# A change to a kernel

A Trainium2 kernel in raw Bass. Each change is traced through the code before it is run; then its result is given, and at the end why.

## The inputs

From the reference program:

~~~python
kernel_name = 'mk_decoder_preln_d2_seqx_r8_51af06'
~~~

The reference program's inputs, by name, type and shape:

~~~text
x: float32 [32, 128, 128]
ctx_1024: float32 [32, 128, 128]
itok_S_0_31: int32 [128]
L0_attn_W_DQ: float32 [64, 8]
L0_attn_W_UQ: float32 [8, 64]
L0_attn_W_DKV: float32 [128, 8]
L0_attn_W_UKV: float32 [16, 128]
L0_attn_W_QR: float32 [64, 8]
L0_attn_W_KR: float32 [64, 8]
L0_attn_W_O: float32 [8, 8]
L0_attn_q_norm_w: float32 [8]
L0_attn_k_norm_w: float32 [8]
L0_xattn_Wq: float32 [128, 128]
L0_xattn_Wkv: float32 [128, 16]
L0_xattn_Wc: float32 [128, 128]
L0_ffn_wf: float32 [128, 128]
L0_ffn_uf: float32 [128, 128]
L0_ffn_bf: float32 [128]
L0_ffn_wi: float32 [128, 128]
L0_ffn_ui: float32 [128, 128]
L0_ffn_bi: float32 [128]
L0_ffn_wc: float32 [128, 128]
L0_ffn_uc: float32 [128, 128]
L0_ffn_bc: float32 [128]
L0_ffn_wo: float32 [128, 128]
L0_ffn_uo: float32 [128, 128]
L0_ffn_bo: float32 [128]
L0_ffn_in_c: float32 [128]
L1_attn_Wq: float32 [128, 128]
L1_attn_bq: float32 [128]
L1_attn_Wk: float32 [128, 128]
L1_attn_bk: float32 [128]
L1_attn_Wv: float32 [128, 128]
L1_attn_bv: float32 [128]
L1_attn_Wp: float32 [128, 128]
L1_attn_bp: float32 [128]
L1_attn_Wo: float32 [128, 128]
L1_attn_bo: float32 [128]
L1_attn_u: float32 [1, 16, 1, 8]
L1_attn_v: float32 [1, 16, 1, 8]
L1_ffn_w_gate: float32 [16, 128]
L1_ffn_w1_e: float32 [16, 64, 128]
L1_ffn_w3_e: float32 [16, 64, 128]
L1_ffn_w2_e: float32 [16, 128, 64]
L1_ffn_w1_s: float32 [128, 128]
L1_ffn_w3_s: float32 [128, 128]
L1_ffn_w2_s: float32 [128, 128]
~~~

## The kernel

This version passes the check below. Parts that the changes do not touch are left out, as marked.

~~~python
from contextlib import ExitStack
import concourse.bass as bass
from concourse import mybir
F32 = mybir.dt.float32
BF16 = mybir.dt.bfloat16
I32 = mybir.dt.int32
ALU = mybir.AluOpType
ACT = mybir.ActivationFunctionType
AX = mybir.AxisListType
NB, S, D = 32, 128, 128
H, HD = 16, 8
R, PT = 4, 4
# ... lines 13 to 23 left out
C_ID, C_CAUSAL, C_HEAD, C_REP, C_SIN = 0, 128, 256, 272, 400
# ... lines 25 to 30 left out
def wait(eng, sem, count):
    if isinstance(count, int) and count <= 0:
        return
    eng.wait_ge(sem, count)
# ... lines 35 to 64 left out
def decoder(nc, t, out):
    with ExitStack() as ctx:
# ... lines 67 to 72 left out
        ident = consts[:, C_ID:C_ID + 128]
        identb = sb("identb", [128, 128], BF16)
        causal4 = sb("causal4", [128, PT, 128], BF16)
        psum = ctx.enter_context(nc.psum_tensor("psum", [128, 8, 512], F32))
        bank = [psum[:, i, :] for i in range(8)]
        quads = [b.rearrange("s (p k) -> s p k", p=PT) for b in bank]
# ... lines 79 to 84 left out
        xn = sb("xn", [S, 1, D])
        xnT = sb("xnT", [D, S])
# ... lines 87 to 120 left out
        KEYS = 192
# ... lines 122 to 125 left out
        w_cx = sb("w_cx", [D, D])
# ... lines 127 to 129 left out
        key_top = sb("key_top", [128, KEYS], BF16)
        key_rest = sb("key_rest", [128, KEYS])
        kstack = sb("kstack", [128, 4, KEYS], BF16)
# ... lines 133 to 212 left out
        [A.proj, A.sq, A.ms, A.mse, A.rr, A.qn, A.qtop, A.kn1, A.kn2, A.kn, A.ktop, A.split, A.hs, A.v,
         A.qT_ps, A.qT, A.kT_ps, A.kT, A.s, A.mx, A.nm, A.again_ps, A.again, A.s2, A.p, A.o, A.on,
         A.x] = sems(
            "a", "proj sq ms mse rr qn qtop kn1 kn2 kn ktop split hs v qT_ps qT kT_ps kT s mx nm again_ps again s2 p o "
            "on x")
        norm = sems("norm", "stats aggr var rstd xn xnT_ps xnT")
        def share_norm(q, base):
            q.base = base
            q.stats, q.aggr, q.var, q.rstd, q.xn, q.xnT_ps, q.xnT = norm
# ... lines 222 to 224 left out
            q.first = first
            q.oT, q.oT_ps, q.rec = way_back
        share_back(A, 0)
        A.weights, A.out_free, A.attn_free = A.p, A.on, A.x
        A.max_bank, A.score_bank, A.out_bank = bank[0:2], bank[2:4], bank[4]
        A.ln_bank, A.proj_bank, A.head_bank, A.key_bank = bank[5], bank[5], bank[6], bank[7]
        A.again_bank = A.head_bank
        A.shared_v, A.stacked = None, True
        B = Phase()
        [B.proj, B.q, B.kv, B.split, B.ks, B.vT_ps, B.v, B.qT_ps, B.qT, B.s, B.mx, B.nm, B.again_ps, B.again,
         B.s2, B.s2b, B.p, B.pb, B.o, B.on, B.aT_ps, B.aT, B.y, B.x] = sems(
            "b", "proj q kv split ks vT_ps v qT_ps qT s mx nm again_ps again s2 s2b p pb o on aT_ps aT y "
            "x")
        share_norm(B, NB)
        share_back(B, NB)
# ... lines 240 to 246 stand in the diff
        [C.g, C.g2, C.f, C.c, C.keep, C.fresh, C.cell, C.zero_cell, C.scaled, C.padded, C.z, C.h, C.hT_ps, C.x] = sems(
            "c", "g g2 f c keep fresh cell zero_cell scaled padded z h hT_ps x")
        share_norm(C, 2 * NB)
        C.ln_bank = bank[2]
        STEP_GROUPS = NB // 4
        C.two_bank, C.third_bank = bank[0:2], bank[3:5]
        C.h_bank, C.hT_bank = bank[0:2], bank[3:5]
        P = Phase()
        [P.proj, P.q, P.split, P.v, P.bias, P.qT_ps, P.qT, P.kT_ps, P.kT,
         P.e, P.es, P.s, P.add, P.less, P.p, P.pT_ps, P.o, P.on, P.aT_ps, P.aT,
         P.y, P.x, P.bqs, P.zeroed, P.pos, P.shift, P.padded, P.parts] = sems(
            "d", "proj q split v bias qT_ps qT kT_ps kT e es s add less p pT_ps o "
            "on aT_ps aT y x bqs zeroed pos shift padded parts")
        P.skewed, P.placed = sems("d_skewed", "0 1 2 3"), sems("d_placed", "0 1 2 3")
        share_norm(P, 2 * NB + NB // 4)
# ... lines 262 to 268 left out
        P.prob_bank, P.out_bank, P.ln_bank, P.pos_bank, P.head_bank = bank[2:4], bank[4], bank[5], bank[6], bank[7]
        P.shared_v, P.stacked = None, True
        P.attn_space, P.y_space = P.ln_bank[:, 128:128 + S], P.ln_bank[:, 256:256 + D]
# ... lines 272 to 280 left out
        E.ln_bank = bank[5]
        E.y_bank = bank[0:2]
        def ln_group_first(dve, q, g):
            prev = g + q.base
# ... lines 285 to 288 left out
        def ln_group_second(dve, q, g, par):
            prev = g + q.base
            wait(dve, q.stats, prev + 1)
            wait(dve, q.xn, prev - 1)
# ... lines 293 to 303 left out
        def ln_group_rstd(pool, q, g):
            wait(pool, q.var, q.base + g + 1)
            wait(pool, q.xn, q.base + g - 1)
            pool.tensor_tensor(out=rstd4[:, at(4 * g, 4)], in0=vareps4[:, at(4 * g, 4)], in1=minus_half[:, 0:4], op=ALU.pow).then_inc(q.rstd, 1)
        def ln_group_apply(dve, q, g, par):
            wait(dve, q.rstd, q.base + g + 1)
            wait(dve, q.xnT_ps, q.base + g)
# ... lines 311 to 313 left out
            last.then_inc(q.xn, 1)
# ... lines 315 to 339 left out
        def turn_group(pe, q, n):
            wait(pe, q.xn, q.base + n + 1)
            wait(pe, q.xnT, q.base + n)
            for k in range(4):
                last = pe.transpose(q.ln_bank[:, k * S:(k + 1) * S], xn4[:, k, :], ident)
            last.then_inc(q.xnT_ps, 1)
# ... lines 346 to 350 left out
        F.h1_bank, F.h3_bank = bank[0:2], bank[2:4]
        F.combine_bank, F.y_bank, F.ln_bank, F.gate_bank = bank[4], bank[5], bank[6], bank[7]
# ... lines 353 to 359 left out
        def ln_stats(dve, q, b, prev):
            prev = prev + q.base
            wait(dve, q.aggr, prev)
            dve.bn_stats(stats[:, :], X[:, at(b), :]).then_inc(q.stats, 1)
            wait(dve, q.stats, prev + 1)
            wait(dve, q.xn, prev)
            wait(dve, q.var, prev)
            dve.memset(carrier[0:1, :], 0.0)
            dve.bn_aggr(meanvar[:, :], stats[:, :]).then_inc(q.aggr, 1)
            wait(dve, q.aggr, prev + 1)
            wait(dve, q.rstd, prev)
            dve.tensor_scalar(vareps[:, :], meanvar[:, 1:2], LN_EPS, None, ALU.add).then_inc(q.var, 1)
        def turn_xn(pe, q, n, free, free_count):
            wait(pe, q.xn, q.base + n + 1)
            wait(pe, free, free_count)
            pe.transpose(q.ln_bank[:, 0:S], xn[:, 0, :], ident).then_inc(q.xnT_ps, 1)
        def save_xnT(act, q, n, dst, free, free_count):
            wait(act, q.xnT_ps, q.base + n + 1)
            wait(act, free, free_count)
            act.activation(dst, q.ln_bank[:, 0:S], ACT.Copy).then_inc(q.xnT, 1)
# ... lines 380 to 399 left out
        def first_part(act, which, slots, src, sem):
            n = slots[0][1]
            act.activation(part_slots(which, slots, 0), src.unsqueeze(2).broadcast_to([S, H, n, HD]), ACT.Copy).then_inc(sem, 1)
# ... lines 403 to 411 left out
        def turn_stack(pe, q, which, sem, to=None):
            turned = (q.head_bank if to is None else to).bitcast(BF16).rearrange("k (t s) -> k t s", s=S)
# ... lines 414 to 416 left out
        def save_stack(act, q, ps, sem, dst, n, free=None, free_count=0):
# ... lines 418 to 420 left out
            act.activation(dst.rearrange("k t s -> k (t s)"), q.head_bank.bitcast(BF16), ACT.Copy).then_inc(sem, 1)
# ... lines 422 to 426 left out
        def turn_attn(pe, q, n):
            wait(pe, q.on, n + 1)
            wait(pe, q.aT, n)
            pe.transpose(q.attn_space, attn[:, 0, :, :].rearrange("s h d -> s (h d)"), ident).then_inc(q.aT_ps, 1)
        def save_attnT(act, q, n):
            wait(act, q.aT_ps, n + 1)
            wait(act, q.y, n)
            act.activation(attnT[:, :], q.attn_space, ACT.Copy).then_inc(q.aT, 1)
        def output(pe, q, n, weights):
            wait(pe, q.aT, n + 1)
            wait(pe, q.x, n)
            pe.matmul(q.y_space, attnT[:, :], weights, start=True, stop=True).then_inc(q.y, 1)
        def residual_y(dve, q, n):
            wait(dve, q.y, n + 1)
            dve.tensor_tensor(X[:, at(n), :], X[:, at(n), :], q.y_space.unsqueeze(1), ALU.add)\
               .then_inc(q.x, 1)
        def ln_rstd(pool, q, n):
            wait(pool, q.var, q.base + n + 1)
            wait(pool, q.xn, q.base + n)
            pool.tensor_tensor(out=rstd[:, :], in0=vareps[:, :], in1=minus_half[:, 0:1], op=ALU.pow).then_inc(q.rstd, 1)
        def ln_apply(dve, q, b, n):
            wait(dve, q.rstd, q.base + n + 1)
            wait(dve, q.xnT_ps, q.base + n)
            dve.tensor_scalar(xn[:, :, :], X[:, at(b), :], meanvar[:, 0:1], rstd[:, 0:1],
                              ALU.subtract, ALU.mult).then_inc(q.xn, 1)
        def row_max(dve, q, n, r):
# ... lines 453 to 459 left out
            dve.tensor_reduce(out, scores, AX.X, ALU.max, negate=True).then_inc(q.mx, 1)
        def exps(act, q, n, r):
            wait(act, q.mx, n * R + r + 1)
# ... lines 463 to 467 left out
        def turn_probs(pe, q, n, r):
            wait(pe, q.mixed, n * R + r + 1)
            wait(pe, q.pT, n * R + r - 1)
            for p in range(PT):
                last = pe.transpose(q.prob_bank[r % 2][:, p * S:(p + 1) * S], q.probs[:, r % 2, p, :], ident)
# ... lines 473 to 487 left out
        def save_outT(act, q, n):
            wait(act, q.o, (n + 1) * R)
            wait(act, q.oT_ps, q.first + n)
            act.activation(outT[:, :, :].rearrange("k r s -> k (r s)"), q.out_bank, ACT.Copy).then_inc(q.oT, 1)
        def turn_out(pe, q, n):
            wait(pe, q.oT, q.first + n + 1)
            for r in range(R):
                last = pe.transpose(q.out_bank[:, r * S:(r + 1) * S], outT[:, r, :], ident)
# ... lines 496 to 521 left out
        def _(sp):
# ... lines 523 to 530 left out
            for dst, src in [(w_qx[:, :], t["L0_xattn_Wq"]), (w_cx[:, :], t["L0_xattn_Wc"])]:
# ... lines 532 to 570 left out
            def shift_positions(n, four, left):
                par = four % 2
                later = not isinstance(n, int) or n > 0
                write_rows(n, par, 0)
                if later:
                    read_shifted(n - 1, 1 - par, 2)
                write_rows(n, par, 1)
                if later:
# ... lines 579 to 610 left out
        def _(pool):
# ... lines 612 to 643 left out
            def body(b, four, left):
# ... lines 645 to 652 left out
                if left >= 6:
                    ln_rstd(pool, A, b + 6)
            pool.wait_ge(k0.ones, 2)
            ln_rstd(pool, A, 0)
            ln_rstd(pool, A, 1)
            rms_rsqrt(0, 0, 0)
            rms_rsqrt(0, 0, 1)
            ln_rstd(pool, A, 2)
# ... lines 661 to 663 left out
            ln_rstd(pool, A, 3)
            rms_rsqrt(2, 0, 0)
            rms_rsqrt(2, 0, 1)
            ln_rstd(pool, A, 4)
            rms_rsqrt(3, 1, 0)
            rms_rsqrt(3, 1, 1)
            ln_rstd(pool, A, 5)
            body_quads(pool, body, tail=2)
            residual(NB - 1)
            def cross_attention():
                def key_top_1(n, par):
                    wait(pool, B.kv, n + 1)
                    wait(pool, B.ks, 4 * n)
                    pool.sem_inc(k0.carry, 1)
                    pool.tensor_copy(key_top[:, :], k3T[:, par, 0:KEYS]).then_inc(B.ks, 1)
# ... lines 679 to 682 left out
                def query_parts(n, par):
                    wait(pool, B.q, 2 * n + 2)
                    pool.sem_inc(k0.carry, 1)
                    pool.tensor_tensor(out=rest[:, :, :], in0=staged[:, par, :, :], in1=part_slots(par, LEFT_SLOTS, 0)[:, :, 0, :],
                                       op=ALU.subtract).then_inc(B.split, 1)
                    wait(pool, B.split, 3 * n + 1)
                    pool.sem_inc(k0.carry, 1)
                    twice = LEFT_SLOTS[1][1]
                    pool.tensor_copy(part_slots(par, LEFT_SLOTS, 1), rest[:, :, :].unsqueeze(2).broadcast_to([S, H, twice, HD]))\
                        .then_inc(B.split, 1)
                    wait(pool, B.split, 3 * n + 2)
                    pool.tensor_tensor(out=part_slots(par, LEFT_SLOTS, 2)[:, :, 0, :], in0=rest[:, :, :],
                                       in1=part_slots(par, LEFT_SLOTS, 1)[:, :, 0, :], op=ALU.subtract).then_inc(B.split, 1)
                def body(b, four, left):
                    par = four % 2
# ... lines 698 to 705 stand in the diff
                for n in range(2):
                    ln_rstd(pool, B, n)
                    query_parts(n, n)
# ... lines 709 to 714 stand in the diff
                pool.memset(parts3[:, :, :], 0.0).then_inc(F.zeroed, 1)
                body_quads(pool, body)
            cross_attention()
            def recurrence():
                pool.wait_ge(B.x, NB)
                ln_group_rstd(pool, C, 0)
                with pool.Fori(1, STEP_GROUPS) as g:
                    ln_group_rstd(pool, C, g)
            recurrence()
            def relative_attention():
                def output_bias(n):
                    wait(pool, P.xn, P.base + n + 1)
                    pool.tensor_tensor(out=X[:, at(n), :], in0=X[:, at(n), :], in1=bias_rows[:, 6:7, :], op=ALU.add)\
                        .then_inc(P.bias, 1)
                def split(n, which):
# ... lines 730 to 733 left out
                def body(b, par, left):
                    if left >= 3:
                        split(b + 3, Q)
                    if left >= 4:
                        ln_rstd(pool, P, b + 4)
# ... lines 739 to 745 left out
                for n in range(3):
                    ln_rstd(pool, P, n)
# ... lines 748 to 752 left out
                ln_rstd(pool, P, 3)
# ... lines 754 to 790 left out
        def _(dve):
            dve.wait_ge(ld.c, 16)
            dve.wait_ge(ld.w, LOADS)
            dve.tensor_copy(identb[:, :], ident).then_inc(k0.cast, 1)
# ... lines 795 to 801 left out
            dve.tensor_copy(avT[:, :], bank[0][0:HD, 0:HD]).then_inc(k0.fold, 1)
            dve.wait_ge(k0.fold, 3)
            dve.tensor_copy(small[:, 0:2, :], bank[1][0:HD, 0:2 * HD].rearrange("e (w d) -> e w d", w=2)).then_inc(k0.fold, 1)
            dve.tensor_tensor(small[:, 2, :], bank[1][0:HD, 2 * HD:3 * HD], qnws[0:HD, :], ALU.mult).then_inc(k0.fold, 1)
            dve.tensor_copy(small[:, 3, :], bank[1][0:HD, 3 * HD:4 * HD]).then_inc(k0.fold, 1)
            dve.wait_ge(k0.fold, 7)
            hmask = consts[:, C_HEAD:C_HEAD + H].unsqueeze(2).broadcast_to([128, H, HD])
            for w in range(4):
                dve.tensor_tensor(wblk[:, w, :, :],
                                  bank[2][:, w * HD:(w + 1) * HD].unsqueeze(1).broadcast_to([128, H, HD]),
# ... lines 812 to 844 left out
            def largest(n, par, r):
# ... lines 846 to 849 left out
                dve.tensor_reduce(rowmax[:, par, first:first + 2 * PT - 1:2], A.max_bank[r % 2].rearrange("s (p k) -> s p k", p=PT),
                                  AX.X, ALU.max, negate=True).then_inc(A.mx, 1)
            def place_max(n, par):
                top, low = stacks[:, par, :, MAX_SLOT:MAX_SLOT + 1], stacks[:, par, :, MAX_SLOT + 1:MAX_SLOT + 2]
                wait(dve, A.mx, (n + 1) * R)
# ... lines 855 to 858 left out
            def body(b, four, left):
# ... lines 860 to 869 left out
                if left >= 5:
                    ln_apply(dve, A, b + 5, b + 5)
# ... lines 872 to 882 left out
                if left >= 6:
                    ln_stats(dve, A, b + 6, b + 6)
# ... lines 885 to 893 left out
            ln_stats(dve, A, 0, 0)
            ln_apply(dve, A, 0, 0)
            ln_stats(dve, A, 1, 1)
            ln_apply(dve, A, 1, 1)
            rms_sum(0)
            ln_stats(dve, A, 2, 2)
            stack_head(0)
            rms_sum(1)
            ln_apply(dve, A, 2, 2)
            stack_head(1)
            ln_stats(dve, A, 3, 3)
# ... lines 905 to 907 left out
            ln_apply(dve, A, 3, 3)
# ... lines 909 to 911 left out
            ln_stats(dve, A, 4, 4)
            rms_sum(3)
            ln_apply(dve, A, 4, 4)
# ... lines 915 to 917 left out
            ln_stats(dve, A, 5, 5)
            body_quads(dve, body, tail=2)
            normalise(dve, A, NB - 1)
            def cross_attention():
                def key_rest_of(n, par):
                    wait(dve, B.ks, 4 * n + 1)
                    dve.scalar_tensor_tensor(out=key_rest[:, :], in0=key_top[:, :], scalar=consts[:, C_PARTS:C_PARTS + 1],
                                             in1=k3T[:, par, 0:KEYS], op0=ALU.mult, op1=ALU.add).then_inc(B.ks, 1)
# ... lines 926 to 931 left out
                def largest(n, par, r):
                    wait(dve, B.s, n * R + r + 1)
                    if r == 0:
                        wait(dve, B.nm, 2 * (n - 1))
                    dve.tensor_reduce(rowmax[:, par, PT * r:PT * r + PT].rearrange("s (h b) -> s b h", b=2), B.max_space,
                                      AX.X, ALU.max, negate=True).then_inc(B.mx, 1)
                def place_max(n, par):
                    top, low = stacks[:, par, :, MAX_SLOT:MAX_SLOT + 1], stacks[:, par, :, MAX_SLOT + 1:MAX_SLOT + 2]
                    wait(dve, B.mx, (n + 1) * R)
                    wait(dve, B.qT_ps, n + 1)
                    dve.tensor_copy(top, rowmax[:, par, :].unsqueeze(2)).then_inc(B.nm, 1)
                    wait(dve, B.nm, 2 * n + 1)
                    dve.tensor_tensor(low, rowmax[:, par, :].unsqueeze(2), top, ALU.subtract).then_inc(B.nm, 1)
                def body(b, four, left):
                    par = four % 2
                    later = not isinstance(b, int) or b > 0
                    if left >= 1:
# ... lines 949 to 969 stand in the diff
                dve.tensor_scalar(w_qx[:, :], w_qx[:, :], SCALE, None, ALU.mult).then_inc(k0.wqx, 1)
                dve.wait_ge(k0.kvzero, 1)
                for slots, cols in [(slice(0, USED // HD), w_kv[:, 0:HD]), (slice(USED // HD, USED // HD + 1), w_kv[:, HD:2 * HD])]:
                    n = slots.stop - slots.start
                    dve.tensor_copy(w_kvx[:, :, slots, :], cols.unsqueeze(1).unsqueeze(1).broadcast_to([D, 2, n, HD])).then_inc(k0.wqx, 1)
                dve.tensor_reduce(one_rows[:, :], ident.rearrange("s (a t) -> s a t", a=2)[:, :, MAX_SLOT:MAX_SLOT + 2], AX.XY, ALU.add)\
                   .then_inc(k0.wqx, 1)
                dve.wait_ge(A.x, NB)
                for n in range(2):
                    ln_stats(dve, B, n, n)
                    ln_apply(dve, B, n, n)
                    key_rest_of(n, n)
                    key_stack(n, n)
                ln_stats(dve, B, 2, 2)
                ln_apply(dve, B, 2, 2)
                for r in range(R):
# ... lines 986 to 991 stand in the diff
            cross_attention()
            def recurrence():
                def cell(s):
                    wait(dve, C.f, s + 1)
                    dve.scalar_tensor_tensor(out=keep[:, :], in0=gates[:, 0, :], scalar=1.0, in1=cell2[:, :],
                                             op0=ALU.add, op1=ALU.mult).then_inc(C.keep, 1)
                    wait(dve, C.c, s + 1)
                    dve.scalar_tensor_tensor(out=fresh[:, :], in0=gates[:, 1, :], scalar=1.0, in1=gates[:, 2, :],
                                             op0=ALU.add, op1=ALU.mult).then_inc(C.fresh, 1)
                    wait(dve, C.fresh, s + 1)
                    dve.scalar_tensor_tensor(out=cell2[:, :], in0=keep[:, :], scalar=0.5, in1=fresh[:, :],
                                             op0=ALU.mult, op1=ALU.add).then_inc(C.cell, 1)
                dve.wait_ge(ld.g, LOADS_C)
                dve.tensor_scalar(uc[:, 0:2, :], uc[:, 0:2, :], 0.25, None, ALU.mult).then_inc(C.scaled, 1)
# ... lines 1006 to 1008 left out
                dve.tensor_tensor(part_marks[:, 0:1], ident[0:3, 1:2], ident[0:3, 2:3], ALU.add).then_inc(C.scaled, 1)
                dve.tensor_scalar(bias3[:, 0:2, :], bias3[:, 0:2, :], 0.5, None, ALU.mult).then_inc(C.scaled, 1)
                dve.wait_ge(C.scaled, 6)
                dve.tensor_scalar(part_marks[:, 1:2], ident[0:3, 2:3], -1.0, None, ALU.mult).then_inc(C.scaled, 1)
# ... lines 1013 to 1102 left out
            def relative_attention():
# ... lines 1104 to 1107 left out
                def norm(n):
                    ln_stats(dve, P, n, n)
                    ln_apply(dve, P, n, n)
# ... lines 1111 to 1124 left out
                def body(b, par, left):
                    later = not isinstance(b, int) or b > 0
                    take_max(b, 1)
                    if left >= 4:
                        ln_stats(dve, P, b + 4, b + 4)
                    if later:
# ... lines 1131 to 1139 left out
                    if later:
                        residual_y(dve, P, b - 1)
                    if left >= 4:
                        ln_apply(dve, P, b + 4, b + 4)
# ... lines 1144 to 1163 left out
                residual_y(dve, P, NB - 1)
# ... lines 1165 to 1305 left out
        def _(act):
            def square_heads(n):
                wait(act, A.proj, n + 1)
                wait(act, A.ms, n)
                act.activation(squares[:, :, :].rearrange("s h d -> s (h d)"), A.proj_bank[:, 0:2 * D], ACT.Square).then_inc(A.sq, 1)
            def save_projected(n, four):
                wait(act, A.proj, n + 1)
# ... lines 1313 to 1315 left out
                act.activation(projected[:, four, :, :, :].rearrange("s w h d -> s (w h d)"), A.proj_bank, ACT.Copy).then_inc(A.hs, 1)
# ... lines 1317 to 1326 left out
            def save_keys(n, four):
                wait(act, A.kT_ps, n + 1)
                wait(act, A.s2, (n - 3) * R)
                act.activation(keysT[:, four, :, :].rearrange("k t s -> k (t s)"), A.key_bank.bitcast(BF16), ACT.Copy).then_inc(A.kT, 1)
            def save_again(n, par):
                wait(act, A.again_ps, n + 1)
                wait(act, A.s2, (n - 1) * R)
                act.activation(shiftedT[:, par, :, :].rearrange("k t s -> k (t s)"), A.again_bank.bitcast(BF16), ACT.Copy)                   .then_inc(A.again, 1)
# ... lines 1335 to 1338 left out
            def body(b, four, left):
# ... lines 1340 to 1352 left out
                if left >= 5:
                    save_xnT(act, A, b + 5, xnT[:, :], A.proj, b + 5)
# ... lines 1355 to 1360 left out
            def project_head(n):
                save_xnT(act, A, n, xnT[:, :], A.proj, n)
                square_heads(n)
                save_projected(n, n % 4)
            def stack_head(n):
                top_query(n, n)
                top_key(n)
                save_queries(n, n)
                save_keys(n, n)
            project_head(0)
            project_head(1)
            stack_head(0)
            project_head(2)
            stack_head(1)
            project_head(3)
            save_again(0, 0)
            project_head(4)
            top_query(2, 0)
            top_key(2)
# ... lines 1380 to 1385 stand in the diff
                    queries = B.ln_bank[:, 128:256].rearrange("s (h d) -> s h d", h=H)
                    act.activation(staged[:, par, :, :], queries, ACT.Copy).then_inc(B.q, 1)
                    wait(act, B.again_ps, n - 1)
                    first_part(act, par, LEFT_SLOTS, queries, B.q)
                def save_kv(n, par):
                    wait(act, B.proj, n + 1)
                    wait(act, B.ks, 4 * (n - 1))
                    wait(act, B.vT_ps, n - 1)
                    act.activation(k3T[:, par, :], B.ln_bank[:, 256:512], ACT.Identity, bias=one_rows[:, 0:1], scale=1.0).then_inc(B.kv, 1)
                def save_v(n, four):
                    wait(act, B.vT_ps, n + 1)
                    wait(act, B.o, (n - 3) * R)
                    act.activation(v8[:, four, 0, 0:HD], B.ln_bank[:, USED:USED + HD], ACT.Copy)
                    for half in range(2):
                        rows = slice(half * STACK, (half + 1) * STACK)
                        last = act.activation(v8[rows, four, 1 + half, 0:HD], B.ln_bank[rows, BOTH + USED:BOTH + USED + HD], ACT.Copy)
# ... lines 1402 to 1404 left out
                def save_again(n, par):
# ... lines 1406 to 1408 left out
                    act.activation(shiftedT[:, par, :, :].rearrange("k t s -> k (t s)"), B.ln_bank.bitcast(BF16), ACT.Copy)\
                       .then_inc(B.again, 1)
# ... lines 1411 to 1415 left out
                    wait(act, B.s2b, 2 * n + j + 1)
                    wait(act, B.o, n * R + 2 * j - 2)
                    act.activation(probs_sum[:, j, :, :].rearrange("k p s -> k (p s)"), B.sum_bank, ACT.Exp).then_inc(B.pb, 1)
                def body(b, four, left):
                    par = four % 2
                    later = not isinstance(b, int) or b > 0
                    if later:
                        save_outT(act, B, b - 1)
                    exps_turned(b, 0)
                    exps_turned(b, 1)
                    exps_sum(b, 0)
                    if left >= 2:
                        save_q(b + 2, par)
                        save_kv(b + 2, par)
                    if later:
# ... lines 1431 to 1436 stand in the diff
                    if left >= 2:
# ... lines 1438 to 1456 stand in the diff
            cross_attention()
            def recurrence():
                def activate(s, par):
                    wait(act, C.g, s + 1)
                    act.activation(gates[:, 0:2, :].rearrange("m g s -> m (g s)"), C.two_bank[par][:, 0:2 * S], ACT.Tanh).then_inc(C.f, 1)
                    wait(act, C.g2, s + 1)
                    act.activation(gates[:, 2, :], C.third_bank[par][:, 0:S], ACT.Tanh).then_inc(C.c, 1)
                act.wait_ge(B.x, NB)
                act.wait_ge(C.scaled, 2)
                def save_group(g):
                    wait(act, C.xnT_ps, C.base + g + 1)
                    act.activation(seqT[:, at(4 * g, 4), :], C.ln_bank.rearrange("d (b s) -> d b s", b=4), ACT.Copy).then_inc(C.xnT, 1)
                def body(g, left):
                    for k in range(4):
# ... lines 1471 to 1491 left out
            def relative_attention():
                def save_rows(n, par, r):
                    wait(act, P.e, n * R + r + 1)
                    wait(act, P.skewed[r], 16 * (n - 1))
                    act.activation(pos_rows[:, par, r * PT:(r + 1) * PT, 1:S + 1],
                                   P.pos_bank.rearrange("s (p k) -> s p k", p=PT), ACT.Copy).then_inc(P.es, 1)
                def stage(n, four):
                    wait(act, P.proj, n + 1)
                    wait(act, P.split, splits(n, Q))
                    act.activation(staged[:, Q:K + 1, :, :].rearrange("s w h d -> s (w h d)"), P.ln_bank[:, 128:384], ACT.Copy).then_inc(P.q, 1)
                    wait(act, P.o, (n - 3) * R)
                    act.activation(values[:, four, :, 0:HD], P.ln_bank[:, 384:512].rearrange("s (h d) -> s h d", h=H), ACT.Copy)\
# ... lines 1504 to 1512 left out
                def body(b, four, left):
                    par = four % 2
                    later = not isinstance(b, int) or b > 0
                    if later:
# ... lines 1517 to 1520 left out
                    if left >= 3:
                        save_xnT(act, P, b + 3, xnT[:, :], P.proj, b + 3)
# ... lines 1523 to 1532 left out
                    if later:
# ... lines 1534 to 1540 left out
                act.activation(posT[:, :, :].rearrange("k t s -> k (t s)"), P.head_bank.bitcast(BF16), ACT.Copy).then_inc(P.pos, 1)
                squash(0, 0)
                squash(1, 1)
                save_xnT(act, P, 0, xnT[:, :], P.proj, 0)
# ... lines 1545 to 1551 left out
                save_xnT(act, P, 1, xnT[:, :], P.proj, 1)
# ... lines 1553 to 1563 left out
                save_xnT(act, P, 2, xnT[:, :], P.proj, 2)
# ... lines 1565 to 1574 left out
            def position_weights():
# ... lines 1576 to 1578 left out
                for g in range(NB // 4):
                    wait(act, E.xnT_ps, E.base + g + 1)
                    act.activation(seqT[:, 4 * g:4 * g + 4, :], E.ln_bank.rearrange("d (b s) -> d b s", b=4), ACT.Copy).then_inc(E.xnT, 1)
                    for j in (2 * g, 2 * g + 1):
                        gather_one(act, act.copy, j // 8, 8 + j % 8, E.by_act)
                def save_y(i):
                    wait(act, E.mm, i + 1)
                    wait(act, E.written[i % 4], 16 * (NB + i // 4))
                    act.activation(y_chunk[i % 4].rearrange("b c o -> b (c o)"), E.y_bank[i % 2], ACT.Copy).then_inc(E.ev, 1)
# ... lines 1588 to 1592 left out
            def experts():
                def save_group(g, gpar):
                    wait(act, F.xnT_ps, F.base + g + 1)
                    act.activation(xT[:, gpar, :, :].rearrange("d b s -> d (b s)"), F.ln_bank, ACT.Copy).then_inc(F.xnT, 1)
# ... lines 1597 to 1601 left out
                def save_combine(g, gpar):
                    wait(act, F.cT_ps, g + 1)
                    act.activation(combineT[:, gpar, :, :].rearrange("e b s -> e (b s)"), F.gate_bank, ACT.Copy)\
# ... lines 1605 to 1625 left out
        def _(pe):
            pe.wait_ge(ld.c, 16)
            pe.wait_ge(ld.w, LOADS)
            pe.matmul(bank[0][0:HD, 0:HD], w_ukvT[:, HD:2 * HD], w_dkv[:, :], start=True, stop=True).then_inc(k0.fold, 1)
            pe.matmul(bank[1][0:HD, 0:HD], w_dq[:, :], w_uqT[:, :], start=True, stop=True)
            pe.matmul(bank[1][0:HD, HD:2 * HD], w_dkv[:, :], w_ukvT[:, 0:HD], start=True, stop=True)
            pe.matmul(bank[1][0:HD, 2 * HD:3 * HD], w_kr[:, :], w_qr[:, :], start=True, stop=True)
# ... lines 1633 to 1635 left out
            pe.matmul(bank[1][0:HD, 3 * HD:4 * HD], avT[:, :], w_oT[:, :], start=True, stop=True).then_inc(k0.fold, 1)
            pe.wait_ge(k0.fold, 6)
            pe.matmul(bank[2][:, 0:4 * HD], consts[0:HD, C_REP:C_REP + 128], small[:, :, :].rearrange("e w d -> e (w d)"),
                      start=True, stop=True).then_inc(k0.fold, 1)
            def project(n):
                wait(pe, A.xnT, n + 1)
                pe.matmul(A.proj_bank, xnT[:, :], wblk[:, :, :, :].rearrange("e w h d -> e (w h d)"),
                          start=True, stop=True).then_inc(A.proj, 1)
            def turn_normed(n):
                wait(pe, A.sq, n)
                turn_xn(pe, A, n, A.hs, n)
            def masks(n, r):
                for k in range(2):
                    wait(pe, A.mx, n * R + r + k - 1)
# ... lines 1650 to 1668 left out
            def scores_turned(n, par, four, r):
                if r == 0:
                    wait(pe, A.again, n + 1)
# ... lines 1672 to 1679 left out
            def turn_queries(n, par):
                wait(pe, A.split, 6 * n + 3)
                wait(pe, A.qT, n)
                wait(pe, A.again, n - 1)
# ... lines 1684 to 1688 left out
            def turn_again(n, par, queries):
                wait(pe, A.nm, 2 * n + 2)
                wait(pe, A.again, n)
                wait(pe, A.qT, queries)
                turn_stack(pe, A, par, A.again_ps)
            def body(b, four, left):
# ... lines 1695 to 1708 left out
                if left >= 1:
                    turn_again(b + 1, 1 - par, b + 3 if left >= 2 else NB)
                if left >= 5:
                    turn_normed(b + 5)
# ... lines 1713 to 1724 left out
            turn_normed(0)
            project(0)
            turn_normed(1)
# ... lines 1728 to 1730 left out
            turn_normed(2)
            project(2)
            masks(0, 0)
            scores(0, 0, 0, 0)
            turn_queries(1, 1)
            turn_keys(1)
            masks(0, 2)
            scores(0, 0, 0, 2)
            turn_normed(3)
            project(3)
            turn_again(0, 0, 2)
            masks(1, 0)
            scores(1, 1, 1, 0)
            turn_normed(4)
            project(4)
            body_quads(pe, body, tail=2)
            turn_out(pe, A, NB - 1)
            def cross_attention():
# ... lines 1749 to 1754 stand in the diff
                    sums = B.ln_bank[:, 384:512].rearrange("s (c k) -> s c k", c=2)
                    for c in range(2):
                        last = pe.matmul(sums, both, ctxT[:, at(n), c * 64:(c + 1) * 64].broadcast_to([D, 2, 64]),
                                         start=(c == 0), stop=(c == 1))
                    last.then_inc(B.proj, 1)
                def turn_v(n, par):
                    wait(pe, B.kv, n + 1)
                    wait(pe, B.q, 2 * n + 2)
                    for w in range(2):
                        last = pe.transpose(B.ln_bank[:, w * 128:(w + 1) * 128], k3T[:, par, w * 128:(w + 1) * 128], ident)
                    last.then_inc(B.vT_ps, 1)
# ... lines 1766 to 1780 stand in the diff
                        wait(pe, B.ks, 4 * (n + 1))
                    wait(pe, B.mx, n * R + r)
                    for p in range(PT):
                        half = p % 2
                        rows = slice(half * STACK, half * STACK + USED)
                        last = pe.matmul(B.max_space[:, half, p // 2, :], qT[rows, par, (PT * r + p) // 2, :],
                                         kstack[rows, four, :], start=True, stop=True)
                    last.then_inc(B.s, 1)
                def moving(par, r):
                    half, first = (r % 2) * STACK, head(r, 0) // 2
                    return shiftedT[half:half + STACK, par, first:first + PT, :].rearrange("k t s -> k (t s)")
                def score_turned(n, par, four, r):
                    if r == 0:
                        wait(pe, B.again, n + 1)
                    wait(pe, B.p, n * R + r - 1)
# ... lines 1796 to 1798 left out
                def score_sums(n, par, four, j):
                    wait(pe, B.pb, 2 * n + j)
                    pe.sem_inc(k0.carry, 1)
                    for half in range(2):
                        rows = slice(half * STACK, (half + 1) * STACK)
                        last = pe.matmul(B.sum_bank[rows, :], kstack[rows, four, BOTH:KEYS], moving(par, 2 * j + half),
                                         start=True, stop=True)
                    last.then_inc(B.s2b, 1)
                def weigh(n, four, r):
                    wait(pe, B.p, n * R + r + 1)
                    if r == 0:
                        wait(pe, B.v, n + 1)
                        wait(pe, B.on, n)
                    for p in range(PT):
                        pe.matmul(B.out_bank[p * GW:(p + 1) * GW, r * S:(r + 1) * S], v8[:, four, 0, :], probsT[:, r % 2, p, :],
                                  start=True, stop=False, skip_group_check=True)
                    wait(pe, B.pb, 2 * n + r // 2 + 1)
                    for p in range(PT):
                        last = pe.matmul(B.out_bank[p * GW:(p + 1) * GW, r * S:(r + 1) * S], v8[:, four, 1 + r % 2, :],
                                         probs_sum[:, r // 2, p, :], start=False, stop=True, skip_group_check=True)
                    last.then_inc(B.o, 1)
                def body(b, four, left):
                    par, next_four, after_four = four % 2, (four + 1) % 4, (four + 2) % 4
                    later = not isinstance(b, int) or b > 0
                    score_turned(b, par, four, 0)
                    score_turned(b, par, four, 1)
                    score_sums(b, par, four, 0)
                    if left >= 1:
                        score(b + 1, 1 - par, next_four, 1)
                    if later:
                        turn_out(pe, B, b - 1)
                    if left >= 2:
                        project(b + 2)
                    if left >= 1:
                        score(b + 1, 1 - par, next_four, 2)
# ... lines 1834 to 1863 stand in the diff
                for r in range(R):
# ... lines 1865 to 1871 stand in the diff
                output(pe, B, NB - 1, w_cx[:, :])
            cross_attention()
            def recurrence():
                def gate_space(g, par):
                    return C.third_bank[par][:, 0:S] if g == 2 else C.two_bank[par][:, g * S:(g + 1) * S]
                def inputs(s, par):
                    wait(pe, C.c, s - 1)
                    pe.sem_inc(k0.carry, 1)
                    for g in range(3):
                        pe.matmul(gate_space(g, par), bias3_parts[:, g, :], ones3[:, :], start=(g != 1), stop=False, skip_group_check=True)
                    for g in range(3):
                        pe.matmul(gate_space(g, par).unsqueeze(1), wx[:, g, :], seqT[:, at(s), :],
                                  start=False, stop=False, skip_group_check=True)
                def state(s, par):
                    wait(pe, C.cell, s + 1)
# ... lines 1887 to 1892 left out
                def body(g, left):
                    for k in range(4):
                        if left >= 1 or k < 3:
                            if k == 3:
                                wait(pe, C.xnT, C.base + g + 2)
                            inputs(4 * g + k + 1, (k + 1) % 2)
                        if left >= 1 and k == 0 and (not isinstance(g, int) or g > 0):
                            turn_half(1).then_inc(C.xnT_ps, 1)
                        if left >= 2 and k == 3:
                            wait(pe, C.xn, C.base + g + 3)
                            wait(pe, C.xnT, C.base + g + 2)
# ... lines 1904 to 1906 left out
                def turn_half(half):
                    for k in (2 * half, 2 * half + 1):
                        last = pe.transpose(C.ln_bank[:, k * S:(k + 1) * S], xn4[:, k, :], ident)
# ... lines 1910 to 1914 left out
                wait(pe, C.xnT, C.base + 1)
# ... lines 1916 to 1928 left out
                def turn_hidden(g, par):
                    wait(pe, C.h, g + 1)
                    wait(pe, C.x, g - 1)
                    for k in range(4):
                        last = pe.transpose(C.hT_bank[par][:, k * S:(k + 1) * S], hidden[:, par, k, :], ident)
# ... lines 1934 to 1940 left out
            def relative_attention():
                def project(n):
                    wait(pe, P.xnT, P.base + n + 1)
                    pe.matmul(P.ln_bank[:, 128:512], ones3[:, :], qkv_parts[:, :, :].rearrange("e w d -> e (w d)"), start=True, stop=False)
                    pe.matmul(P.ln_bank[:, 128:512], xnT[:, :], wqkv[:, :, :].rearrange("e w d -> e (w d)"),
                              start=False, stop=True).then_inc(P.proj, 1)
# ... lines 1947 to 1985 left out
                def turn_normed(n):
                    wait(pe, P.x, n - 4)
                    turn_xn(pe, P, n, P.v, n)
                def turn_less(n, r):
                    wait(pe, P.less, n * R + r + 1)
                    wait(pe, P.p, n * R + r - 1)
                    for p in range(PT):
                        last = pe.transpose(P.prob_bank[r % 2][:, p * S:(p + 1) * S], summed[:, r % 2, p, :], ident)
                    last.then_inc(P.pT_ps, 1)
                def body(b, four, left):
                    par, after, on = four % 2, (four + 1) % 4, (four + 2) % 4
                    later = not isinstance(b, int) or b > 0
# ... lines 1998 to 2002 left out
                    if later:
                        turn_out(pe, P, b - 1)
                    if left >= 3:
                        turn_normed(b + 3)
# ... lines 2007 to 2022 left out
                    if later:
# ... lines 2024 to 2028 left out
                    if later:
                        output(pe, P, b - 1, w_o1[:, :])
# ... lines 2031 to 2043 left out
                turn_xn(pe, P, 0, P.v, 0)
# ... lines 2045 to 2050 left out
                turn_xn(pe, P, 1, P.v, 1)
# ... lines 2052 to 2065 left out
                turn_xn(pe, P, 2, P.v, 2)
# ... lines 2067 to 2078 left out
                output(pe, P, NB - 1, w_o1[:, :])
            relative_attention()
            def position_weights():
# ... lines 2082 to 2095 left out
                pe.wait_ge(E.xnT, E.base + NB // 4)
# ... lines 2097 to 2099 left out
            def experts():
                def gate(g, gpar):
                    wait(pe, F.xnT, F.base + g + 1)
# ... lines 2103 to 2139 left out
                def body(g, par, left):
                    later = not isinstance(g, int) or g > 0
                    first_up(g, par, 0)
                    second_up(g, par, 0)
                    if later:
# ... lines 2145 to 2217 left out
~~~

## The check

Each version is built for the chip and then run in the instruction-level simulator with its race detector on. The run must end, and the outputs must be finite and agree with the reference within bounds. A version can fail by a data race, a semaphore race, a deadlock, NaN or inf, wrong values, a read of memory that it has not written, or a refusal by the build. The simulator fills memory that was never written with NaN and refuses most reads of bytes that still belong to an earlier tile.

## Change 1, to the kernel above

~~~diff
--- before.py
+++ after.py
@@ -240,7 +240,8 @@
         B.attn_free = B.aT_ps
         B.max_space = psum[:, 0:2, 0:2 * KEYS].rearrange("s b (h k) -> s b h k", h=2)
         B.score_bank, B.sum_bank, B.out_bank, B.ln_bank, B.head_bank = bank[2:4], bank[4], bank[5], bank[6], bank[7]
-        B.attn_space, B.y_space = B.head_bank[:, 0:S], B.head_bank[:, S:S + D]
+        B.attn_space, B.y_space = bank[0][:, 2 * KEYS:2 * KEYS + S], bank[1][:, 2 * KEYS:2 * KEYS + D]
+        B.xn_space = B.ln_bank[:, 256:256 + S]
         B.stacked = True
         probs_sum = probs
         C = Phase()
@@ -698,8 +699,8 @@
                     if left >= 2:
                         query_parts(b + 2, par)
                         key_top_1(b + 2, par)
-                    if left >= 3:
-                        ln_rstd(pool, B, b + 3)
+                    if left >= 4:
+                        ln_rstd(pool, B, b + 4)
                     if left >= 2:
                         key_top_2(b + 2)
                 pool.wait_ge(A.x, NB)
@@ -709,6 +710,7 @@
                     key_top_1(n, n)
                     key_top_2(n)
                 ln_rstd(pool, B, 2)
+                ln_rstd(pool, B, 3)
                 pool.memset(qkv_parts[:, :, :], 0.0).then_inc(P.padded, 1)
                 pool.memset(bias3_parts[:, :, :], 0.0).then_inc(C.padded, 1)
                 pool.memset(spreadb[:, :, :], 0.0).then_inc(F.zeroed, 1)
@@ -949,21 +951,21 @@
                         largest(b + 1, 1 - par, 1)
                     if later:
                         normalise(dve, B, b - 1)
-                    if left >= 3:
-                        ln_stats(dve, B, b + 3, b + 3)
+                    if left >= 4:
+                        ln_stats(dve, B, b + 4, b + 4)
                     if left >= 1:
                         largest(b + 1, 1 - par, 2)
                     if left >= 2:
                         key_rest_of(b + 2, par)
-                    if later:
-                        residual_y(dve, B, b - 1)
                     if left >= 1:
                         largest(b + 1, 1 - par, 3)
                         place_max(b + 1, 1 - par)
                     if left >= 2:
                         key_stack(b + 2, (four + 2) % 4)
-                    if left >= 3:
-                        ln_apply(dve, B, b + 3, b + 3)
+                    if later:
+                        residual_y(dve, B, b - 1)
+                    if left >= 4:
+                        ln_apply(dve, B, b + 4, b + 4)
                     if left >= 2:
                         largest(b + 2, par, 0)
                 dve.wait_ge(ld.b, LOADS_B)
@@ -986,6 +988,8 @@
                     largest(0, 0, r)
                 place_max(0, 0)
                 largest(1, 1, 0)
+                ln_stats(dve, B, 3, 3)
+                ln_apply(dve, B, 3, 3)
                 body_quads(dve, body)
                 normalise(dve, B, NB - 1)
                 residual_y(dve, B, NB - 1)
@@ -1380,6 +1384,10 @@
             body_quads(act, body, tail=2)
             save_outT(act, A, NB - 1)
             def cross_attention():
+                def save_normed(n):
+                    wait(act, B.xnT_ps, B.base + n + 1)
+                    wait(act, B.proj, n)
+                    act.activation(xnT[:, :], B.xn_space, ACT.Copy).then_inc(B.xnT, 1)
                 def save_q(n, par):
                     wait(act, B.proj, n + 1)
                     wait(act, B.split, 3 * (n - 1))
@@ -1431,6 +1439,8 @@
                         save_attnT(act, B, b - 1)
                     if left >= 2:
                         save_v(b + 2, (four + 2) % 4)
+                    if left >= 3:
+                        save_normed(b + 3)
                     exps_turned(b, 2)
                     exps_turned(b, 3)
                     exps_sum(b, 1)
@@ -1438,19 +1448,17 @@
                         save_queries(b + 2, par)
                     if left >= 1:
                         save_again(b + 1, 1 - par)
-                    if left >= 3:
-                        save_xnT(act, B, b + 3, xnT[:, :], B.proj, b + 3)
                 act.wait_ge(A.x, NB)
                 act.wait_ge(k0.kvzero, 5)
                 act.wait_ge(k0.wqx, 4)
                 for n in range(2):
-                    save_xnT(act, B, n, xnT[:, :], B.proj, n)
+                    save_normed(n)
                     save_q(n, n)
                     save_kv(n, n)
                     save_v(n, n)
                     save_queries(n, n)
                 save_again(0, 0)
-                save_xnT(act, B, 2, xnT[:, :], B.proj, 2)
+                save_normed(2)
                 body_quads(act, body)
                 save_outT(act, B, NB - 1)
                 save_attnT(act, B, NB - 1)
@@ -1749,6 +1757,7 @@
                 def project(n):
                     wait(pe, B.xnT, B.base + n + 1)
                     wait(pe, B.v, n)
+                    wait(pe, B.again, n - 1)
                     pe.matmul(B.ln_bank[:, 128:256], xnT[:, :], w_qx[:, :], start=True, stop=True)
                     both = w_kvx[:, :, :, :].rearrange("e a t d -> e (a t d)")
                     pe.matmul(B.ln_bank[:, 256:384].unsqueeze(1), both, ctxT[:, at(n), :], start=True, stop=True)
@@ -1766,15 +1775,17 @@
                 def turn_queries(n, par):
                     wait(pe, B.split, 3 * n + 3)
                     wait(pe, B.qT, n)
-                    wait(pe, B.x, n - 2)
                     turn_stack(pe, B, par, B.qT_ps)
                 def turn_again(n, par, valued):
                     wait(pe, B.nm, 2 * n + 2)
                     wait(pe, B.v, valued)
                     turn_stack(pe, B, par, B.again_ps, B.ln_bank)
-                def turn_normed(n):
-                    wait(pe, B.again, n - 1)
-                    turn_xn(pe, B, n, B.v, n)
+                def turn_normed(n, again):
+                    wait(pe, B.xn, B.base + n + 1)
+                    wait(pe, B.again, again)
+                    wait(pe, B.q, 2 * n)
+                    wait(pe, B.kv, n)
+                    pe.transpose(B.xn_space, xn[:, 0, :], ident).then_inc(B.xnT_ps, 1)
                 def score(n, par, four, r):
                     if r == 0:
                         wait(pe, B.qT, n + 1)
@@ -1834,30 +1845,36 @@
                     weigh(b, four, 0)
                     weigh(b, four, 1)
                     if later:
+                        wait(pe, B.mx, (b + 1) * R + 3 if left >= 1 else NB * R)
                         turn_attn(pe, B, b - 1)
+                    if left >= 3:
+                        turn_normed(b + 3, b + 1)
                     if left >= 2:
                         turn_v(b + 2, par)
-                    if later:
-                        output(pe, B, b - 1, w_cx[:, :])
                     if left >= 1:
+                        if later:
+                            wait(pe, B.aT, b)
                         score(b + 1, 1 - par, next_four, 3)
                     score_turned(b, par, four, 2)
                     score_turned(b, par, four, 3)
                     score_sums(b, par, four, 1)
+                    if later:
+                        wait(pe, B.mx, (b + 2) * R if left >= 1 else NB * R)
+                        output(pe, B, b - 1, w_cx[:, :])
                     if left >= 2:
                         turn_queries(b + 2, par)
-                    weigh(b, four, 2)
                     if left >= 1:
                         turn_again(b + 1, 1 - par, b + 3 if left >= 2 else NB)
+                    weigh(b, four, 2)
                     weigh(b, four, 3)
                     if left >= 2:
+                        if later:
+                            wait(pe, B.x, b)
                         score(b + 2, par, after_four, 0)
-                    if left >= 3:
-                        turn_normed(b + 3)
                 pe.wait_ge(A.x, NB)
                 pe.wait_ge(k0.wqx, 3)
                 for n in range(2):
-                    turn_normed(n)
+                    turn_normed(n, 0)
                     project(n)
                     turn_v(n, n)
                     turn_queries(n, n)
@@ -1865,7 +1882,7 @@
                     score(0, 0, 0, r)
                 turn_again(0, 0, 2)
                 score(1, 1, 1, 0)
-                turn_normed(2)
+                turn_normed(2, 1)
                 body_quads(pe, body)
                 turn_out(pe, B, NB - 1)
                 turn_attn(pe, B, NB - 1)
~~~

### Trace

1. Hunks in order.
 - Setup: `B.attn_space` moves to bank 0 columns 384:512 and `B.y_space` to bank 1 columns 384:512. New `B.xn_space` is bank 6 columns 256:384.
 - Pool: `ln_rstd` runs one batch further ahead, for b+4, with an extra `ln_rstd(pool, B, 3)` in the prologue.
 - DVE: `ln_stats` and `ln_apply` move to b+4. `residual_y(b-1)` moves after `key_stack`. Batch 3 is normalised in the prologue.
 - ACT: `save_xnT` becomes `save_normed`, placed right after `save_v` instead of at the end of the body.
 - PE, `project`: gains a wait on `B.again`.
 - PE, `turn_queries`: loses its wait on `B.x`.
 - PE, `turn_normed`: gets new waits and a new target, and moves up between `turn_attn` and `turn_v`.
 - PE, `output`: moves after `score_sums(b, ..., 1)`.
 - PE, `turn_again`: moves ahead of `weigh(b, four, 2)`.
 - PE, body: waits on `B.mx`, `B.aT` and `B.x` appear around the uses of banks 0 and 1.

2. Do the new attention and output spaces fit beside the score space? `KEYS = 192`, so `max_space` takes columns 0:384 of banks 0 and 1. 2*192 = 384 and 384 + 128 = 512, so both fit. The byte ranges are disjoint, but the Trainium skill's PSUM page says two engines on one bank and quadrant collide even at disjoint columns, so order on the bank matters.

3. Bank 0, body b = 1. PE issues `score(2, ..., 2)`, then waits for `B.mx` >= 2*4+3 = 11, the count after `largest(2, ..., 2)`. DVE is therefore out of banks 0 and 1 when `turn_attn(0)` writes bank 0. ACT reads it in `save_attnT(0)`, which raises `B.aT` to 1. PE waits `B.aT` >= 1 before `score(2, ..., 3)`. On the last body, b = 31, the wait is NB*R = 128, all the maxima. Bank 0 is covered.

4. Bank 1, body b = 1. `output(0)` waits for `B.mx` >= 12, so `largest(2, ..., 3)` is over, and for `B.aT` >= 1. DVE reads in `residual_y(0)`, making `B.x` = 1. PE waits `B.x` >= b = 1 before `score(3, ..., 0)`. The closing `output(31)` waits `B.x` >= 31 through `output` itself. At b = 0 nothing is written to either space. This is covered too.

5. Does removing `wait(pe, B.x, n - 2)` from `turn_queries` expose bank 7? That wait guarded `y_space` in `head_bank`. Bank 7 no longer holds `y_space` or `attn_space`, and `wait(pe, B.qT, n)` still covers the previous stack. It closes.

6. Could the new order deadlock? In body b, DVE needs `score(b+1, ..., 3)`, which needs `B.aT` >= b. That needs `turn_attn(b-1)`, which needs `largest(b+1, ..., 2)` and `normalise(b-1)`, both earlier on DVE. ACT reaches `save_attnT` after `save_kv(b+2)`, fed by `project(b+2)`, earlier on PE. `residual_y` comes after `key_stack(b+2)`, which the Pool parts feed; `key_stack`'s own waits are left out. In the prologue, `ln_apply(3)` needs `xnT_ps` at base+3 from `turn_normed(2, 1)`, which needs `save_again(0)` and nothing later on DVE. Pool's `ln_rstd(3)` waits `xn` base+3, already produced by `ln_apply(2)`. No cycle is seen.

7. Is `xn_space` free when `turn_normed(b+3, b+1)` writes it? At b = 0 it is `turn_normed(3, 1)`: `B.q` >= 6 means `save_q(2)` is over, `B.kv` >= 3 means `save_kv(2)` has read columns 256:512, and `B.again` >= 1 means `save_again(0)` has read the bank. `B.xn` >= base+4 means the rows are written. The write side closes.

8. Does ACT's read of `xn_space` collide with `turn_v(2)` in the same bank? `save_normed(3)` follows `save_v(2)` on ACT, and `save_v(2)` waits `vT_ps` >= 3, after `turn_v(2)`. The PSUM page says ScalarE's queue is strict FIFO, so `save_normed(3)` starts after that wait has been met. This closes.

9. What is PE's next write to bank 6 after `turn_v(2)`? In body 0 it is `turn_again(1, 1, 3)`: `turn_stack(pe, B, par, B.again_ps, B.ln_bank)`. Its view is the whole bank as bf16, 1024 elements, read back entire by `save_again` through `B.ln_bank.bitcast(BF16)`. It therefore covers columns 256:384, the `xn_space` bytes. Its waits are `B.nm` >= 4 and `B.v` >= 3. `B.v` = 3 comes from `save_v(2)`, and `save_normed(3)` is the next ACT instruction after it. The wait names the predecessor of the read, not the read.

10. Does any other edge cover `save_normed(3)` before `turn_again(1)`? PE instructions in between:
 - `score(1, ..., 3)`: waits `B.mx`. In later bodies it also waits `B.aT`, from `save_attnT`, before `save_v` on ACT.
 - `score_turned(0, ..., 2)` and `(…, 3)`: `B.p` >= 1 and >= 2, from `exps_turned(0, 0)` and `(0, 1)`, both before `save_v`.
 - `score_sums(0, ..., 1)`: `B.pb` >= 1, from `exps_sum(0, 0)`, also before.
 - `turn_queries(2)`: `B.split` >= 9, from Pool `query_parts(2)`, fed by `save_q(2)`; `B.qT` >= 2, from `save_queries(1)` in the prologue.
 - `B.nm` >= 4: from `place_max(1)`, which needs `B.mx` = 8 and `qT_ps`, a DVE and PE chain. Its DVE predecessors, `key_rest_of(2)` included, reach ACT no further than `save_kv(2)`.
 None reaches past `save_v(2)`. The wait on `B.xnT` >= base+4 sits in `project(3)`, in the next body.

11. Did the old order have such an edge? Before the change `weigh(b, four, 2)` stood ahead of `turn_again`, and its `B.p` >= 4b+3 comes from `exps_turned(b, 2)`, which now follows `save_normed` on ACT. That would have ordered the pair, but the diff puts `turn_again` first. A middle trip, b = 10: `turn_again(11, 1, 13)` waits `B.v` >= 13 and `B.nm` >= 24, while `save_normed(13)` is the following ACT instruction. The gap is the same for every body with `left >= 3`. For `left` below 3 there is no `save_normed`. The body of `turn_stack` is left out in part, but its callers carry the waits on the printed lines.

12. Other placements. `xnT` is overwritten by `save_normed(b+3)` after `B.proj` >= b+3, so `project(b+2)` has read it. `xn` is rewritten by `ln_apply(b+4)` after `xnT_ps` reaches base+b+4, so `turn_normed(b+3)` is over. `project`'s new `B.again` wait protects bank 6 from `save_again`. Prologue: `turn_normed(2, 1)` comes after `turn_again(0)` and waits `B.again` >= 1. All close.

13. Weighing: banks 0 and 1 are well fenced, and no deadlock or build refusal appears. One pair stands open on every body from b = 0: PE writing all of bank 6 in `turn_again(b+1)` against ACT reading `xn_space` in `save_normed(b+3)`. In time ACT may usually be far ahead, which would leave the values right, but nothing orders the two, and the race detector is on. The forecast is a data race on PSUM bank 6.

Verdict before the run: it fails with a data race (chance of passing: 17 in 100).

### Result

The version failed with a data race.

~~~text
PsumBankConflict: PSUM bank conflict (core 0): PE WRITE(psum) and the earlier Activation READ(psum) both use PSUM bank 6, partitions 0-31, and nothing orders them: the earlier instruction is Activation instruction #422 and engine PE is only synchronized with Activation instructions through #420.
Prior Instruction I-8485 : ACT Activation out=[dt.float32@v8_set+32:[[384, 64], [1, 8]]] in=[dt.float32@psum_set+3248:[[4096, 64], [1, 8]], 0, 1, 0] func=ActivationFunctionType.Copy 
Current Instruction I-12821 :  PE Matmult wait:S[b_kv]>=1 out=[dt.float32@psum_set+3328:[[4096, 128], [1, 128]]] in=[dt.float32@consts_set:[[802, 128], [1, 128]], dt.float32@xn_set:[[128, 128], [1, 128]]] start_tensor_calc=True stop_tensor_calc=True is_transpose=True tile_size=(128, 128) tile_position=(0, 0)  update:S[norm_xnT_ps]++1
~~~

## Trying a fix

The message names another pair than steps 9 to 11. PE's transpose waits `b_kv` >= 1 and writes psum offset 3328 = 6*512 + 256, so it is the prologue's `turn_normed(1, 0)`. ACT's #422 reads offset 3248, column 176, in `save_v(0)`. PE knows ACT only through #420. On ACT `save_v(0)` follows `save_kv(0)`, so `B.q` >= 2 and `B.kv` >= 1 stop short. The old `turn_xn(pe, B, n, B.v, n)` waited for it; the rewritten `turn_normed` dropped that. The body is covered, since `project(b + 2)` waits `B.v` >= b+2 first. The prologue needs `B.v` >= n in its loop; inside `turn_normed`, `B.v` >= n would deadlock the body. The same slip stands at `turn_again`, whose `B.v` precedes `save_normed(b+3)`: it needs `B.xnT` >= base+b+4.

~~~diff
--- before.py
+++ after.py
@@ -1865,4 +1865,6 @@
                         turn_queries(b + 2, par)
                     if left >= 1:
+                        if left >= 3:
+                            wait(pe, B.xnT, B.base + b + 4)
                         turn_again(b + 1, 1 - par, b + 3 if left >= 2 else NB)
                     weigh(b, four, 2)
@@ -1875,4 +1877,5 @@
                 pe.wait_ge(k0.wqx, 3)
                 for n in range(2):
+                    wait(pe, B.v, n)
                     turn_normed(n, 0)
                     project(n)
~~~

`B.v` >= 1 puts `save_v(0)` before `turn_normed(1, 0)`, and `turn_v(0)`, which feeds it, is earlier on PE. `B.xnT` >= base+b+4 puts `save_normed(b+3)` before `turn_again(b+1)`; its producers `turn_normed(b+3)` and `project(b+2)` are earlier on PE too, so no cycle appears. With `left` below 3 no such read exists and no wait is added. What remains is a hidden second fault around banks 0 and 1 or in left-out waits. A pass is likely. Chance of passing: 83 in 100.

The patched version passed the check.

The run confirms that the prologue wait ends the reported conflict and that the two waits together neither deadlock nor leave another failure in the check; the patched version was not run on a chip. The patch cures the fault. The `turn_again` hunk was not tested alone. That `save_v` raises `B.v` after its last copy rests on a left-out line.

## Why change 1 failed

Deciding rule, from the message and the PSUM page: one bank and quadrant, nothing ordering the engines. Before the change `turn_xn` itself waited for `B.v`; `project(1)` still does, but after the write. The columns are disjoint, yet the page says a ScalarE read with a TensorE write there raises a collision and mostly spoils the read, so a chip could return wrong values when the two overlap in time (not run).

The trace in hindsight. Right outcome, mainly by another cause. The trace's pair, `turn_again(b+1)` against `save_normed(b+3)`, was not reached by the failing run. It looks real in the printed code, and the patched version closes it with a `B.xnT` wait before `turn_again`.

Step 12's "All close." holds only for the placements it lists: of the prologue's `turn_normed` calls it tested only `turn_normed(2, 1)` and passed over n = 1.

Step 13 is false: "One pair stands open on every body from b = 0". The prologue pair was open too, and bodies with `left` below 3 have no `save_normed`, as step 11 says.

Step 7 holds for the body, where `project(b+2)` has already waited for `B.v` >= b+2, an edge the step does not name; it never ran the prologue. Step 6 left `key_stack`'s waits unseen; the patched version did not deadlock.

To carry over. When a helper with a wait is replaced by inlined lines, list each wait of the old call and test each new call, the prologue's first trips included, against every access by another engine to the same PSUM bank and quadrant, even at other columns.
